# A change to a kernel

A Trainium2 kernel in Tile for eight cores. Each change is traced through the code before it is run; then its result is given, and at the end why.

## The inputs

From the reference program:

~~~python
kernel_name = 'mk_conv_seq_d1_conv_nchw512_r2_243efe'
_drawn_inputs = setup_float32
def setup_float32(seed: int=0):
    np.random.seed(seed)
    _w = jnp.asarray
    def _rec_inputs():
        import jax
        import jax.numpy as jnp
        _gk = jax.random.key(0)
        x = -9.26e-05 + 0.9999 * jax.random.normal(jax.random.fold_in(_gk, 1), (32, 256, 48, 48), jnp.float32)
        return x
    x = _rec_inputs()
    def _L0_conv_setup():
        import jax, jax.numpy as jnp
        import numpy as np
        G = 32
        EPS = 1e-05
        N_ITER = 10
        def isqrt_newton_schulz(A, num_iters):
            B, dim, _ = A.shape
            normA = jnp.linalg.norm(A.reshape(B, -1), axis=1)[:, None, None]
            Y = A / normA
            I = jnp.eye(dim, dtype=A.dtype)[None]
            Z = jnp.broadcast_to(I, A.shape)
            for _ in range(num_iters):
                T = 0.5 * (3.0 * I - Z @ Y)
                Y = Y @ T
                Z = T @ Z
            return Z / jnp.sqrt(normA)
        key = jax.random.key(0)
        kx, kw, kb = jax.random.split(key, 3)
        x = jax.random.normal(kx, (32, 256, 48, 48), dtype=jnp.float32)
        weight1 = jnp.eye(G, dtype=jnp.float32)[None] + 0.01 * jax.random.normal(kw, (1, G, G), dtype=jnp.float32)
        bias1 = 0.01 * jax.random.normal(kb, (1, G, 1), dtype=jnp.float32)
        return {'x': x, 'weight1': weight1, 'bias1': bias1}
    _L0_conv_all = _L0_conv_setup()
    _L0_conv_in = {k: v for k, v in _L0_conv_all.items() if k in ('weight1', 'bias1')}
    del _L0_conv_all
    return {'x': x, 'L0_conv_weight1': _L0_conv_in['weight1'], 'L0_conv_bias1': _L0_conv_in['bias1']}
def setup_float32(seed=0):
    import zlib
    import numpy as np
    out = dict(_drawn_inputs(seed))
    spreads = {}
    factors = {'L0_conv_bias1': 5.583}
    for name, (base, spread) in spreads.items():
        noise = np.random.default_rng([zlib.crc32(name.encode()), seed]).standard_normal(out[name].shape)
        drawn = base * np.exp(spread * noise) if base else spread * noise
        out[name] = jnp.asarray(drawn.astype(out[name].dtype))
    for name, factor in factors.items():
        out[name] = (out[name] * factor).astype(out[name].dtype)
    return out
def setup_inputs():
    return {k: jnp.asarray(v).astype(jnp.bfloat16) for k, v in setup_float32(0).items()}
~~~

## The kernel

This version passes the check below.

~~~python
import ml_dtypes
import numpy as np
import concourse.bass as bass
from concourse import mybir
from concourse.libnrt import PhysicalAddress
from concourse.replica_groups import get_dma_mask_from_physical
BF = mybir.dt.bfloat16
F32 = mybir.dt.float32
ALU = mybir.AluOpType
ACT = mybir.ActivationFunctionType
ENG = mybir.EngineType
G = 32
HW = 48 * 48
NT = 18
NS = 4
M = 8 * HW
EPS = 1e-5
N_ITER = 10
XS = 130
def input_shard_spec():
    return {"x": (("core_a", "core_b", "hbm"), None, None, None)}
def _tables():
    p = np.arange(128)
    same_g = (p[:, None] % G == p[None, :] % G).astype(np.float32)
    same_k = (p[:, None] // G == p[None, :] // G).astype(np.float32)
    eye32 = np.eye(128, 32, dtype=np.float32)
    parts = {
        "negi": -np.eye(128) / M,
        "sel": same_g[:, :G],
        "eye": eye32,
        "neps": -EPS * eye32,
        "one": np.ones((128, 32)),
        "nine": 9.0 * eye32,
        "neg3": -3.0 * eye32,
        "fold": same_g / M,
        "mask": same_k,
    }
    off, cols, o = {}, [], 0
    for k, v in parts.items():
        off[k] = (o, v.shape[1])
        cols.append(v.astype(np.float32))
        o += v.shape[1]
    return np.concatenate(cols, axis=1), off
def kernel(tc, ins, outs):
    nc = tc.nc
    x, w1, b1 = ins["x"], ins["L0_conv_weight1"], ins["L0_conv_bias1"]
    out = outs[0]
    tab_np, off = _tables()
    tab_d = nc.inline_tensor(tab_np, name="tab")
    id_d = nc.inline_tensor(np.eye(128).astype(ml_dtypes.bfloat16), name="ident")
    R = slice(0, 32)
    with (
        tc.sbuf_pool(name="res", bufs=1) as res,
        tc.sbuf_pool(name="wk", bufs=2) as wk,
        tc.psum_pool(name="pb", bufs=4) as pb,
        tc.psum_pool(name="pg", bufs=1) as pg,
        tc.psum_pool(name="ps", bufs=3) as ps,
    ):
        recv = res.tile([128, 28, HW], BF, name="recv")
        X = [[res.tile([128, HW], BF, name=f"x{s}_{h}") for h in range(2)] for s in range(NS)]
        tab = res.tile([128, tab_np.shape[1]], F32, name="tab_sb")
        ident = res.tile([128, 128], BF, name="ident_sb")
        w_sb = res.tile([32, 32], BF, name="w_sb")
        wt_sb = res.tile([32, 32], BF, name="wt_sb")
        u0 = res.tile([32, 32], F32, name="u0")
        u03 = res.tile([32, 32], F32, name="u03")
        b_sb = res.tile([128, 1], BF, name="b_sb")
        bias = res.tile([128, 1], F32, name="bias")
        zero = res.tile([128, 512], BF, name="zero")
        xts = [res.tile([128, 2 * NT, XS], BF, name=f"xt{i}") for i in range(2)]
        def T(name, rows=slice(0, 128)):
            o, n = off[name]
            return tab[rows, o : o + n]
        def load(s, h, lo, hi, eng):
            eng.dma_start(
                out=X[s][h][:, lo:hi], in_=x[s, h * 128 : (h + 1) * 128].rearrange("p a b -> p (a b)")[:, lo:hi]
            )
        def big():
            return pb.tile([128, 512], F32, name="big")
        def warm(n):
            wm = big()
            nc.tensor.matmul(wm[:, 0:n], lhsT=zero[:, 0:128], rhs=zero[:, 0:n], start=True, stop=True)
        def gram(s, cuts, dve):
            xt = xts[s % 2]
            g = pg.tile([128, 129], F32, name="gram")
            n = 0
            def turn(h, a, d, b):
                nc.vector.transpose(
                    xt[:, h * NT + a : h * NT + d, 0:128], X[s][h][:, a * 128 : d * 128].rearrange("p (t c) -> p t c", c=128)
                )
                for lo in range(d, b, 5):
                    hi = min(lo + 5, b)
                    tp = big()[:].bitcast(BF)
                    for t in range(lo, hi):
                        nc.tensor.transpose(tp[:, (t - lo) * 128 : (t - lo + 1) * 128], X[s][h][:, t * 128 : (t + 1) * 128], ident[:])
                    nc.scalar.copy(
                        xt[:, h * NT + lo : h * NT + hi, 0:128], tp[:, 0 : (hi - lo) * 128].rearrange("p (t c) -> p t c", c=128)
                    )
            def mul(h, a, d, b):
                nonlocal n
                for u in range(h * NT + a, h * NT + b):
                    nc.tensor.matmul(g[:], lhsT=xt[:, u, 0:128], rhs=xt[:, u, 0:129], start=(n == 0), stop=(n == 2 * NT - 1))
                    n += 1
            pieces = [(h, a, a + d, b) for (a, b), d in zip(zip(cuts, cuts[1:]), dve) for h in range(2)]
            for i, p in enumerate(pieces):
                turn(*p)
                if i > 1:
                    mul(*pieces[i - 2])
            for p in pieces[-2:]:
                mul(*p)
            return g
        def cov(s, g):
            gs = wk.tile([128, 129], F32, name="gs")
            nc.vector.tensor_copy(gs[:], g[:])
            sc = gs[:, 128:129]
            r_ps = ps.tile([1, 32], F32, name="sm")
            nc.tensor.matmul(r_ps[:], lhsT=sc, rhs=T("sel"), start=True, stop=True)
            c_ps = ps.tile([32, 32], F32, name="sm")
            for k in range(4):
                nc.tensor.matmul(c_ps[:], lhsT=T("negi")[:, 32 * k : 32 * k + 32], rhs=gs[:, 32 * k : 32 * k + 32], start=(k == 0), stop=False)
            rp = wk.tile([1, 32], F32, name="rp")
            nc.scalar.mul(rp[:], r_ps[:], 1.0 / M)
            nc.tensor.matmul(c_ps[:], lhsT=T("eye", R), rhs=T("neps", R), start=False, stop=False)
            nc.tensor.matmul(c_ps[:], lhsT=rp[:], rhs=rp[:], start=False, stop=True)
            return c_ps, sc
        def mean_col(sc):
            m_ps = ps.tile([128, 1], F32, name="sm")
            nc.tensor.matmul(m_ps[:], lhsT=T("fold"), rhs=sc, start=True, stop=True)
            mc = wk.tile([128, 1], F32, name="mc")
            nc.scalar.mul(mc[:], m_ps[:], -1.0)
            return mc
        def chain(s, c_ps, sc):
            A = wk.tile([32, 32], F32, name="A")
            nc.vector.tensor_scalar(A[:], c_ps[:], -1.0, None, ALU.mult)
            aa = ps.tile([32, 32], F32, name="sm")
            nc.tensor.matmul(aa[:], lhsT=A[:], rhs=A[:], start=True, stop=True)
            sq = wk.tile([32, 32], F32, name="sq")
            rs = wk.tile([32, 1], F32, name="rs")
            nc.scalar.activation(sq[:], A[:], ACT.Square, accum_out=rs[:])
            q_ps = ps.tile([32, 1], F32, name="sm")
            nc.tensor.matmul(q_ps[:], lhsT=T("one", R), rhs=rs[:], start=True, stop=True)
            mc = mean_col(sc)
            A6 = wk.tile([32, 32], F32, name="A6")
            nc.vector.tensor_scalar(A6[:], A[:], 6.0, None, ALU.mult)
            rq = wk.tile([32, 1], F32, name="rq")
            nc.vector.reciprocal(rq[:], q_ps[:])
            rn = wk.tile([32, 1], F32, name="rn")
            nc.scalar.activation(rn[:], rq[:], ACT.Sqrt)
            rq4 = wk.tile([32, 1], F32, name="rq4")
            nc.vector.tensor_scalar(rq4[:], rq[:], 0.25, None, ALU.mult)
            W = wk.tile([32, 32], F32, name="W")
            nc.vector.scalar_tensor_tensor(W[:], aa[:], rn[:], A6[:], ALU.mult, ALU.subtract)
            p2 = ps.tile([32, 32], F32, name="sm")
            nc.tensor.matmul(p2[:], lhsT=A[:], rhs=W[:], start=True, stop=True)
            A2 = wk.tile([32, 32], F32, name="A2")
            nc.vector.tensor_scalar(A2[:], A[:], rn[:], 2.25, ALU.mult, ALU.mult)
            cf = wk.tile([32, 1], F32, name="cf")
            nc.scalar.activation(cf[:], rn[:], ACT.Sqrt, scale=0.25**N_ITER)
            u_ps = ps.tile([32, 32], F32, name="sm")
            nc.tensor.matmul(u_ps[:], lhsT=A[:], rhs=u0[:], start=True, stop=True)
            P = wk.tile([32, 32], F32, name="P")
            nc.vector.scalar_tensor_tensor(P[:], p2[:], rq4[:], A2[:], ALU.mult, ALU.add)
            U = wk.tile([32, 32], F32, name="U")
            nc.vector.scalar_tensor_tensor(U[:], u_ps[:], rn[:], u03[:], ALU.mult, ALU.subtract)
            cpos = 0
            for k in range(1, N_ITER - 1):
                last = k == N_ITER - 2
                p1 = ps.tile([32, 32], F32, name="sm")
                nc.tensor.matmul(p1[:], lhsT=P[:], rhs=P[:], start=True, stop=True)
                p2 = ps.tile([32, 32], F32, name="sm")
                nc.tensor.matmul(p2[:], lhsT=T("nine", R), rhs=P[:], start=True, stop=False)
                W = wk.tile([32, 32], F32, name="W")
                nc.vector.scalar_tensor_tensor(W[:], P[:], -6.0, p1[:], ALU.mult, ALU.add)
                u_ps = ps.tile([32, 32], F32, name="sm")
                nc.tensor.matmul(u_ps[:], lhsT=T("neg3", R), rhs=U[:], start=True, stop=False)
                nc.tensor.matmul(u_ps[:], lhsT=P[:], rhs=U[:], start=False, stop=True)
                nc.tensor.matmul(p2[:], lhsT=P[:], rhs=W[:], start=False, stop=True)
                U = wk.tile([32, 32], F32, name="U")
                if last:
                    nc.scalar.mul(U[:], u_ps[:], cf[:])
                else:
                    nc.scalar.copy(U[:], u_ps[:])
                    if s == 0 and cpos < 2 * HW:
                        h, lo = divmod(cpos, HW)
                        v = X[0][h][:, lo : lo + HW // 3]
                        nc.scalar.activation(v, v, ACT.Identity, bias=mc[:])
                        cpos += HW // 3
                Pn = wk.tile([32, 32], F32, name="P")
                nc.vector.tensor_scalar(Pn[:], p2[:], 0.25, None, ALU.mult)
                P = Pn
            return P, U, mc
        def apply(s, P, U, mc):
            f_ps = ps.tile([128, 32], F32, name="sm")
            for k in range(4):
                nc.tensor.matmul(f_ps[32 * k : 32 * k + 32, :], lhsT=T("neg3", R), rhs=U[:], start=True, stop=False)
            for k in range(4):
                nc.tensor.matmul(f_ps[32 * k : 32 * k + 32, :], lhsT=P[:], rhs=U[:], start=False, stop=True)
            W = wk.tile([128, 4, 32], BF, name="AT")
            nc.vector.tensor_tensor(
                W[:], f_ps[:].unsqueeze(1).broadcast_to([128, 4, 32]), T("mask").rearrange("p (k g) -> p k g", k=4), ALU.mult
            )
            Wf = W[:].rearrange("p k g -> p (k g)")
            be = bias
            if s:
                mh = wk.tile([128, 2], BF, name="mh")
                nc.scalar.copy(mh[:, 0:1], mc[:])
                nc.vector.tensor_tensor(mh[:, 1:2], mc[:], mh[:, 0:1], ALU.subtract)
                b_ps = ps.tile([128, 1], F32, name="sm")
                nc.tensor.matmul(b_ps[:], lhsT=Wf, rhs=mh[:, 0:1], start=True, stop=False)
                nc.tensor.matmul(b_ps[:], lhsT=Wf, rhs=mh[:, 1:2], start=False, stop=True)
                be = wk.tile([128, 1], F32, name="be")
                nc.vector.tensor_tensor(be[:], bias[:], b_ps[:], ALU.add)
            i = 0
            for h in range(2):
                ed = [0, 256, 512, 1024, 1536, 2048, HW] if s == 0 and h == 0 else [0, 512, 1024, 1536, 2048, HW]
                for lo, hi in zip(ed, ed[1:]):
                    y = big()
                    nc.tensor.matmul(y[:, 0 : hi - lo], lhsT=Wf, rhs=X[s][h][:, lo:hi], start=True, stop=True)
                    dst = X[s][h][:, lo:hi]
                    if i % 2 == 0:
                        nc.scalar.activation(dst, y[:, 0 : hi - lo], ACT.Identity, bias=be[:])
                    else:
                        nc.vector.tensor_scalar(dst, y[:, 0 : hi - lo], be[:], None, ALU.add)
                    i += 1
        cuts0, dve0 = [0, 5, 10, 14, 18], [2, 2, 2, 2]
        with tc.manual_schedule(engines={ENG.PE, ENG.DVE, ENG.Activation, ENG.Pool}):
            nc.vector.memset(zero[:], 0.0)
            for xt in xts:
                nc.gpsimd.memset(xt[:, :, 128:130], 1.0)
            nc.scalar.dma_start(out=ident[:], in_=id_d[:])
            for i, (a, b) in enumerate(zip(cuts0, cuts0[1:])):
                for h in range(2):
                    load(0, h, a * 128, b * 128, nc.scalar if i == 1 else nc.sync)
            nc.scalar.preload_act_table(ACT.Sqrt)
            nc.sync.dma_start(out=w_sb[:], in_=w1[0])
            nc.sync.dma_start(out=tab[:], in_=tab_d[:])
            for k in range(4):
                nc.sync.dma_start(out=b_sb[32 * k : 32 * k + 32], in_=b1[0])
            for s in range(1, NS):
                for h in range(2):
                    load(s, h, 0, HW, nc.sync)
            for _ in range(5):
                warm(512)
            for s in range(NS):
                g = gram(s, cuts0, dve0) if s == 0 else gram(s, [0, 9, 18], [4, 4])
                if s == 0:
                    nc.vector.transpose(wt_sb[:], w_sb[:])
                    nc.vector.tensor_copy(u0[:], wt_sb[:])
                    nc.vector.tensor_scalar(u03[:], u0[:], 3.0, None, ALU.mult)
                    nc.vector.tensor_copy(bias[:], b_sb[:])
                c_ps, sc = cov(s, g)
                P, U, mc = chain(s, c_ps, sc)
                apply(s, P, U, mc)
        groups = [list(range(8))]
        slots = [[recv[:, c * 4 + j] for j in range(4)] for c in range(7)]
        order = [(1, 0), (1, 1), (4, 0), (2, 0), (5, 0), (3, 0), (4, 1), (6, 0), (5, 1), (7, 0), (2, 1), (3, 1), (6, 1), (7, 1)]
        with tc.collective(replica_groups=groups, shared_outs=[recv[:]], sems=42) as cc:
            rsem = [cc.sems[4 * c : 4 * c + 4] for c in range(7)]
            csem = [cc.sems[28 + 2 * c : 30 + 2 * c] for c in range(7)]
            for arm in tc.SwitchCoreId([ENG.Pool, ENG.SP], n=128):
                me = arm.logical % 8
                base = arm.logical - me
                phys = lambda r: _phys(arm, base + r)
                if me == 0:
                    with tc.manual_schedule(engines={ENG.SP, ENG.Pool}):
                        for s in range(NS):
                            for h in range(2):
                                ed = ([0, 512, 1024, HW], [0, 1024, HW])[h] if s == 0 else [0, HW]
                                for lo, hi in zip(ed, ed[1:]):
                                    nc.sync.dma_start(
                                        out=out[s, h * 128 : (h + 1) * 128].rearrange("p a b -> p (a b)")[:, lo:hi],
                                        in_=X[s][h][:, lo:hi],
                                    )
                            for r, h in order:
                                c = r - 1
                                pa_ = phys(r)
                                n_eng = bin(get_dma_mask_from_physical(pa_.phys, arm.pa.phys)).count("1")
                                j = 2 * (s % 2) + h
                                cc.wait_inc(rsem[c][j], n_eng, acquire=[slots[c][j]])
                                nc.sync.dma_start(
                                    out=out[4 * r + s, h * 128 : (h + 1) * 128].rearrange("p a b -> p (a b)"), in_=slots[c][j]
                                )
                                if s < 2 and h == 1:
                                    mask = get_dma_mask_from_physical(arm.pa.phys, pa_.phys)
                                    cc.remote_sem_update(
                                        csem[c][s], pid=pa_.pnc, routing_id=pa_.rid, dma_engine_mask=mask & -mask,
                                        release=[slots[c][j - 1], slots[c][j]],
                                    )
                else:
                    c = me - 1
                    pa_ = phys(0)
                    mask = get_dma_mask_from_physical(arm.pa.phys, pa_.phys)
                    for s in range(NS):
                        if s >= 2:
                            cc.wait_inc(csem[c][s - 2], 1, block_collective=True)
                        for h in range(2):
                            j = 2 * (s % 2) + h
                            cc.remote_dma(
                                slots[c][j], X[s][h][:], remote_sem=rsem[c][j], pid=pa_.pnc, routing_id=pa_.rid, dma_engine_mask=mask
                            )
def _phys(arm, logical):
    from concourse.libnrt import logical_to_physical_core_id
    return PhysicalAddress.from_phys(logical_to_physical_core_id(logical, arm.node_id_4), node_id=arm.node_id_4)
~~~

## The check

Each version is built for the chip and then run in the instruction-level simulator with its race detector on. The run must end, and the outputs must be finite and agree with the reference within bounds. A version can fail by a data race, a semaphore race, a deadlock, NaN or inf, wrong values, a read of memory that it has not written, or a refusal by the build. The simulator fills memory that was never written with NaN and refuses most reads of bytes that still belong to an earlier tile. Tile gives a tile its slot at its first write; tiles of one tag take their slots in the order in which the code first writes them, while other ready work may be reordered; a deadlock over slots is found when the kernel is built.

## Change 1, to the kernel above

~~~diff
--- before.py
+++ after.py
@@ -80,6 +80,16 @@
         def warm(n):
             wm = big()
             nc.tensor.matmul(wm[:, 0:n], lhsT=zero[:, 0:128], rhs=zero[:, 0:n], start=True, stop=True)
+        def fill(f, blocks):
+            for r, c in blocks:
+                nc.tensor.matmul(
+                    f[32 * c : 32 * c + 32, :],
+                    lhsT=zero[32 * r : 32 * r + 32, 0:32],
+                    rhs=zero[32 * r : 32 * r + 32, :],
+                    start=True,
+                    stop=True,
+                    tile_position=(32 * r, 32 * c),
+                )
         def gram(s, cuts, dve):
             xt = xts[s % 2]
             g = pg.tile([128, 129], F32, name="gram")
@@ -123,15 +133,17 @@
             nc.tensor.matmul(c_ps[:], lhsT=T("eye", R), rhs=T("neps", R), start=False, stop=False)
             nc.tensor.matmul(c_ps[:], lhsT=rp[:], rhs=rp[:], start=False, stop=True)
             return c_ps, sc
-        def mean_col(sc):
+        def mean_sum(sc):
             m_ps = ps.tile([128, 1], F32, name="sm")
             nc.tensor.matmul(m_ps[:], lhsT=T("fold"), rhs=sc, start=True, stop=True)
-            mc = wk.tile([128, 1], F32, name="mc")
-            nc.scalar.mul(mc[:], m_ps[:], -1.0)
-            return mc
+            return m_ps
         def chain(s, c_ps, sc):
             A = wk.tile([32, 32], F32, name="A")
             nc.vector.tensor_scalar(A[:], c_ps[:], -1.0, None, ALU.mult)
+            F = None
+            if s == 0:
+                F = big()
+                fill(F, [(1, 1), (2, 2), (3, 3), (1, 2), (2, 3), (3, 1)])
             aa = ps.tile([32, 32], F32, name="sm")
             nc.tensor.matmul(aa[:], lhsT=A[:], rhs=A[:], start=True, stop=True)
             sq = wk.tile([32, 32], F32, name="sq")
@@ -139,13 +151,15 @@
             nc.scalar.activation(sq[:], A[:], ACT.Square, accum_out=rs[:])
             q_ps = ps.tile([32, 1], F32, name="sm")
             nc.tensor.matmul(q_ps[:], lhsT=T("one", R), rhs=rs[:], start=True, stop=True)
-            mc = mean_col(sc)
+            m_ps = mean_sum(sc)
             A6 = wk.tile([32, 32], F32, name="A6")
             nc.vector.tensor_scalar(A6[:], A[:], 6.0, None, ALU.mult)
             rq = wk.tile([32, 1], F32, name="rq")
             nc.vector.reciprocal(rq[:], q_ps[:])
             rn = wk.tile([32, 1], F32, name="rn")
             nc.scalar.activation(rn[:], rq[:], ACT.Sqrt)
+            mc = wk.tile([128, 1], F32, name="mc")
+            nc.scalar.mul(mc[:], m_ps[:], -1.0)
             rq4 = wk.tile([32, 1], F32, name="rq4")
             nc.vector.tensor_scalar(rq4[:], rq[:], 0.25, None, ALU.mult)
             W = wk.tile([32, 32], F32, name="W")
@@ -154,6 +168,8 @@
             nc.tensor.matmul(p2[:], lhsT=A[:], rhs=W[:], start=True, stop=True)
             A2 = wk.tile([32, 32], F32, name="A2")
             nc.vector.tensor_scalar(A2[:], A[:], rn[:], 2.25, ALU.mult, ALU.mult)
+            if s == 0:
+                fill(F, [(1, 1), (2, 2), (3, 3), (1, 2)])
             cf = wk.tile([32, 1], F32, name="cf")
             nc.scalar.activation(cf[:], rn[:], ACT.Sqrt, scale=0.25**N_ITER)
             u_ps = ps.tile([32, 32], F32, name="sm")
@@ -163,18 +179,24 @@
             U = wk.tile([32, 32], F32, name="U")
             nc.vector.scalar_tensor_tensor(U[:], u_ps[:], rn[:], u03[:], ALU.mult, ALU.subtract)
             cpos = 0
+            if s == 0:
+                fill(F, [(2, 3), (3, 1), (1, 3)])
             for k in range(1, N_ITER - 1):
                 last = k == N_ITER - 2
                 p1 = ps.tile([32, 32], F32, name="sm")
                 nc.tensor.matmul(p1[:], lhsT=P[:], rhs=P[:], start=True, stop=True)
                 p2 = ps.tile([32, 32], F32, name="sm")
                 nc.tensor.matmul(p2[:], lhsT=T("nine", R), rhs=P[:], start=True, stop=False)
+                if s == 0:
+                    fill(F, [(1, 1), (2, 2), (3, 3), (1, 2)])
                 W = wk.tile([32, 32], F32, name="W")
                 nc.vector.scalar_tensor_tensor(W[:], P[:], -6.0, p1[:], ALU.mult, ALU.add)
                 u_ps = ps.tile([32, 32], F32, name="sm")
                 nc.tensor.matmul(u_ps[:], lhsT=T("neg3", R), rhs=U[:], start=True, stop=False)
                 nc.tensor.matmul(u_ps[:], lhsT=P[:], rhs=U[:], start=False, stop=True)
                 nc.tensor.matmul(p2[:], lhsT=P[:], rhs=W[:], start=False, stop=True)
+                if s == 0:
+                    fill(F, [(2, 3), (3, 1), (1, 3), (3, 2)])
                 U = wk.tile([32, 32], F32, name="U")
                 if last:
                     nc.scalar.mul(U[:], u_ps[:], cf[:])
@@ -265,7 +287,7 @@
                     with tc.manual_schedule(engines={ENG.SP, ENG.Pool}):
                         for s in range(NS):
                             for h in range(2):
-                                ed = ([0, 512, 1024, HW], [0, 1024, HW])[h] if s == 0 else [0, HW]
+                                ed = ([0, 256, 1024, HW], [0, 1024, HW])[h] if s == 0 else [0, HW]
                                 for lo, hi in zip(ed, ed[1:]):
                                     nc.sync.dma_start(
                                         out=out[s, h * 128 : (h + 1) * 128].rearrange("p a b -> p (a b)")[:, lo:hi],
~~~

### Trace

1. The hunks, in order.
- Hunk 1 adds `fill(f, blocks)`: bf16 zero matmuls with K=32, M=32, N=512 at `tile_position=(32*r, 32*c)`, into partitions 32c..32c+31 of `f`.
- Hunk 2 turns `mean_col` into `mean_sum`, which returns `m_ps` (tag `sm`, 3 slots). In `chain`, for s == 0, it takes `F = big()` (one bank, tag `big`, 4 slots) and fills 6 blocks.
- Hunk 3 moves the `mc` tile and its `nc.scalar.mul` to just after `rn`.
- Hunk 4 adds 4 blocks before `cf`.
- Hunk 5 adds 3 blocks before the loop, 4 after `p2`'s first matmul, and 4 after `p2`'s last.
- Hunk 6 moves an output cut for s=0, h=0 from 512 to 256.

2. Operand legality in `fill`. r and c run over 1..3. `lhsT=zero[32*r : 32*r + 32, 0:32]` and `rhs=zero[32*r : 32*r + 32, :]` start at partitions 32, 64 or 96, so the row position equals the operands' start. The output starts at partition 32c, so the column position matches too. N=512 in fp32 is 2048 bytes, exactly one bank. `zero` is written whole by `nc.vector.memset(zero[:], 0.0)` before the first `warm`. Both operands are bf16. Nothing here calls for a refusal.

3. Does holding `F` through the chain starve tag `big`? During chain(0) no other `big()` call occurs: the next are in `apply`, after the last fill. gram(0) requested its tiles earlier, and their readers are `nc.scalar.copy` calls that precede the chain on ACT. The last fill is on PE, ahead of `apply`'s matmuls in the same stream. No engine reads `F`, so its release follows PE writes only. There is no cycle, and no read of unwritten partitions 0..31.

4. Does the later read of `m_ps` block the three `sm` slots? First writes run r_ps, c_ps, aa, q_ps, m_ps, p2, u_ps, then the loop's p1.
- q_ps needs r_ps released: `rp` has read it.
- m_ps needs c_ps released: A has read it.
- p2 reads W, which reads `aa`; W waits on `rn`, which waits on `rq`, which reads q_ps. All of these precede p2 without needing it.
- u_ps comes behind p2 on PE, when W has read `aa`.
- p1 reads P, which has read p2, so a slot is free even while `m_ps` waits for `nc.scalar.mul(mc[:], m_ps[:], -1.0)`, which now sits behind `rn` on ACT. `rn` needs only `rq`. p1 itself comes after P, which already depends on `rq4` and p2.

The graph is acyclic. A middle trip (k=4) takes three slots, p1, p2, u_ps, each read before reuse: W reads p1, U reads u_ps, Pn reads p2. For s > 0 the count is the same.

5. Is `mc` ready and intact for its readers? Within chain(0) the first reader is `nc.scalar.activation(v, v, ACT.Identity, bias=mc[:])` at k=1, after the mul in ACT order and ordered by Tile as a dependency. For s > 0, `mh` reads it in `apply`. The tag has two slots, one tile per s. The `cpos` pieces still cover 2·HW in six trips (k=1..6), as HW//3 = 768. Values are unchanged.

6. Do the fills disturb the accumulation in `p2` or `u_ps`? At k=1, `p2` is opened with `start=True, stop=False`, then fills run, then `p2` is closed. `F` sits in its own bank, and by the Trainium skill's PSUM page a start clears written bits only in the bank holding its output, over the quadrants written. So p2's bits survive. Fills write zeros, and only into `F`. The values stand.

7. Do the fills collide among themselves in `F`'s bank? First list: `[(1, 1), (2, 2), (3, 3), (1, 2), (2, 3), (3, 1)]`.
- Entry 1: rows 32..63, output partitions 32..63.
- Entry 2: rows 64..95, output partitions 64..95.
- Entry 3: rows 96..127, output partitions 96..127.
- Entry 4: rows 32..63, output partitions 64..95, the same quadrant and the same 512 columns as entry 2, from another row tile.
- Entry 5: partitions 96..127 again, from row tile 2 after row tile 3.
- Entry 6: partitions 32..63, from row tile 3 after row tile 1.

What orders entry 4 after entry 2? Both are PE instructions in queue order, and Tile adds nothing beyond that between two TensorE instructions that write one tile; that suffices except across row tiles, which is this case.

8. Is queue order enough in time? The Trainium skill's TensorE page says matmuls in different array tiles run concurrently, with starts about 4 ns apart, while 512 columns stream for over 200 ns. In-order start and end is stated there, but that does not stop two being in flight together. Entries 2 and 4 are two issues apart, so their streams overlap on disjoint tiles (64,64) and (32,64). The PSUM page states that different row tiles must not access one bank at once, that software must ensure it, and that writes from different row tiles of one tiling mode into one bank × quadrant raise `PSUM_COLLISION`. The conditions are met: one bank (`F`), quadrant 2, rows 1 against 2, both with K=32 and M=32. No semaphore or other engine's instruction stands between them.

9. Could the write of identical zeros excuse it? The rule concerns simultaneous access to the bank, not the bytes. Later lists repeat it: `[(1, 1), (2, 2), (3, 3), (1, 2)]` pairs (2,2) with (1,2), and `[(2, 3), (3, 1), (1, 3), (3, 2)]` pairs (2,3) with (1,3). The chain's own tile-(0,0) matmuls write `sm` banks, so they are not part of the conflict.

10. The output cut. Pieces [0,256), [256,1024), [1024,2304) cover HW without gap or overlap. The [256,1024) store reads `apply`'s pieces 256–512 and 512–1024, both earlier writers that Tile tracks. The remote protocol's `s` stays 3 after the loop, and that code is untouched. This closes.

11. Weighing. Slots, values and stores hold. The one fault found is `fill`'s writes from different row tiles into one quadrant of one bank with only PE queue order, first met at entry 4 of chain(0)'s first list. It arises on every schedule, since that list is fixed PE order. What remains uncertain is whether the checker models row-tile concurrency; if it does not, the version passes. The forecast is a PSUM bank conflict between unordered TensorE writes, reported as a race.

Verdict before the run: it fails with a data race (chance of passing: 30 in 100).

### Result

The version failed with a data race.

~~~text
concourse.bass_interp.WorkerRaceCondition: Worker process crashed during simulation: 1 (exit code 1), 2 (exit code 1), 3 (exit code 1), 4 (exit code 1), 5 (exit code 1), 6 (exit code 1), 7 (exit code 1), 8 (exit code 1)
Worker 1 raised bass_rust.PsumBankConflict: PSUM bank conflict (core 0): PE WRITE(big_266) and the earlier PE WRITE(big_266) both use PSUM bank 3, partitions 64-95, and nothing orders them: the earlier instruction is PE instruction #133 and engine PE is only synchronized with PE instructions through #123. PSUM collision: two Tensor Engine matmuls from different row tiles (stationary operands at SBUF partitions 64 and 32, tiling mode 32x32) write the same PSUM bank quadrant (partitions 64-95 and 64-95) without ordering. The PE array runs different row tiles of one tiling mode concurrently; on t [cut]
Prior Instruction I-268 :  PE Matmult out=[dt.float32@big_266_set+32768:[[512, 32], [1, 512]]] in=[dt.bfloat16@zero_126_set+32768:[[512, 32], [1, 512]], dt.bfloat16@zero_126_set+32768:[[512, 32], [1, 32]]] start_tensor_calc=True stop_tensor_calc=True tile_size=(32, 32) tile_position=(64, 64) ldweights=False  layer=timed_kernel
Current Instruction I-270 :  PE Matmult out=[dt.float32@big_266_set+32768:[[512, 32], [1, 512]]] in=[dt.bfloat16@zero_126_set+16384:[[512, 32], [1, 512]], dt.bfloat16@zero_126_set+16384:[[512, 32], [1, 32]]] start_tensor_calc=True stop_tensor_calc=True tile_size=(32, 32) tile_position=(32, 64) ldweights=False  layer=timed_kernel
Prior Instruction Traceback:
File "kernel.py", line 274, in kernel
P, U, mc = chain(s, c_ps, sc)
File "kernel.py", line 146, in chain
fill(F, [(1, 1), (2, 2), (3, 3), (1, 2), (2, 3), (3, 1)])
File "kernel.py", line 85, in fill
nc.tensor.matmul(
~~~

## Trying a fix

Step 7 found it: #133 is (2, 2) of the first list, stationary at partition 64; the current matmul is (1, 2), stationary at 32. Both write big_266, bank 3, partitions 64-95. One PSUM tile per row tile separates all the lists and keeps every block.

~~~diff
--- before.py
+++ after.py
@@ -84,5 +84,5 @@
             for r, c in blocks:
                 nc.tensor.matmul(
-                    f[32 * c : 32 * c + 32, :],
+                    f[r - 1][32 * c : 32 * c + 32, :],
                     lhsT=zero[32 * r : 32 * r + 32, 0:32],
                     rhs=zero[32 * r : 32 * r + 32, :],
@@ -143,5 +143,5 @@
             F = None
             if s == 0:
-                F = big()
+                F = [big() for _ in range(3)]
                 fill(F, [(1, 1), (2, 2), (3, 3), (1, 2), (2, 3), (3, 1)])
             aa = ps.tile([32, 32], F32, name="sm")
~~~

Each bank now sees one row tile, for which queue order suffices, in all the lists. The new cost is three of the four big slots held through chain(0); the first list writes all three, gram's copies free their earlier tenants, and apply asks for big only after the last fill. PSUM stays at eight banks. The remaining risk is a conflict on reuse by apply's full-array matmuls or a fault hidden so far; both look unlikely. Chance of passing: 88 in 100.

The patched version passed the check.

The pass confirms that the reported collision is gone and shows no second fault; the patched version was not run on a chip. The patch cures the fault: `f[r - 1]` gives each row tile its own bank, so every list keeps all its blocks and no order is added. It gives up the single bank of the change, holding three `big` slots through chain(0), where nothing else asks for one. No other place needs mending.

## Why change 1 failed

The deciding rule is in the message and in the Trainium skill's PSUM page: different row tiles of one tiling mode run concurrently and may not write one bank quadrant unordered, and it falls to software to keep them apart. Before the change, every matmul with K of 32 or less had its stationary operand start at partition 0, so queue order was enough.

The failing version would be expected to end with an error on a chip too: the page measured error 1004 for such writes at 4 or more fp32 columns per matmul.

The trace in hindsight. The forecast was right. Steps 7 and 8 decided it, and both hold: step 7 names the pair and step 8 applies the row-tile rule. The result settles step 11's doubt: the checker does model row-tile concurrency.

Step 10 is false in "The remote protocol's `s` stays 3 after the loop": `for r, h in order:` stands inside `for s in range(NS):`, so that code runs once for each s from 0 to 3. The change does not touch it, and the step's conclusion about the stores stands.

To carry over. When filler matmuls with `tile_position` share one PSUM tile, list row tile against output quadrant for every entry: two row tiles of one tiling mode on one quadrant are not ordered by the PE queue.
